# A change to a kernel

A Trainium2 kernel in raw Bass. Each change is traced through the code before it is run; then its result is given, and at the end why.

## The inputs

From the reference program:

~~~python
kernel_name = 'mk_audio_tower_d1_tok_audfeat768_r4_4eade9'
~~~

The reference program's inputs, by name, type and shape:

~~~text
x: float32 [128, 125, 192]
L0_tok_gamma: float32 [192]
L0_tok_beta: float32 [192]
L0_tok_w: float32 [192]
L0_tok_b: float32 [1]
L0_attn_w_qkv: float32 [192, 2304]
L0_attn_w_out: float32 [768, 192]
L0_attn_b_out: float32 [192]
L0_ffn_shared_gate: float32 [192, 384]
L0_ffn_shared_up: float32 [192, 384]
L0_ffn_shared_down: float32 [384, 192]
L0_ffn_routed_gate: float32 [3, 192, 384]
L0_ffn_routed_up: float32 [3, 192, 384]
L0_ffn_routed_down: float32 [3, 384, 192]
L0_ffn_router_w: float32 [192, 3]
L0_ffn_routing_bias: float32 [3]
~~~

## The kernel

This version passes the check below. Parts that the changes do not touch are left out, as marked.

~~~python
from contextlib import ExitStack
import concourse.bass as bass
from concourse import mybir
ALU = mybir.AluOpType
ACT = mybir.ActivationFunctionType
F32 = mybir.dt.float32
F32R = mybir.dt.float32r
I16 = mybir.dt.int16
AX_X = mybir.AxisListType.X
LN_EPS = 1e-5
HEADS = 12
DH = 64
TOPK = 2
class Group:
# ... lines 15 to 21 left out
    def index(self):
        return self.count(1, 0)
def wait(eng, sem, g, per, k):
    v = g.count(per, k)
    if not isinstance(v, int) or v > 0:
        eng.wait_ge(sem, v)
def wait_apart(eng, sem, g, per, k, passed):
    wait(eng, sem, g, per, k)
    eng.sem_inc(passed, 1)
def audio_tower_kernel(nc, x, gamma, beta, tok_w, tok_b, w_qkv, w_out, b_out, sh_gate, sh_up, sh_down,
                       rt_gate, rt_up, rt_down, router_w, routing_bias, out):
    B, N, D = x.shape
    KEEP = int(N * 0.7)
    GB = 4
    NG = B // GB
    TOK = GB * KEEP
    NT = 3
    TT = TOK // NT
    D1 = 128
    D2 = D - D1
    INNER = HEADS * DH
    E = rt_gate.shape[0]
    NE = E + 1
    I = sh_gate.shape[1]
    IC = I // 128
    HC = NE * IC
    QK = 2 * INNER // 128
    OC = INNER // 128
    HU = 4
    UNITS = GB * HEADS // HU
    PH = HEADS // 2
    VH = INNER // 2
    VW = DH + 1
    NPR = QK + 2 * GB
    WC = 3 * INNER + NE * 2 * I
    PIECE = 768
    NPQ = 3 * INNER // PIECE
# ... lines 59 to 61 left out
    PAIRS = [(b, t) for b in range(GB) for t in range(NT)
             if b * KEEP < (t + 1) * TT and (b + 1) * KEEP > t * TT]
    NP = len(PAIRS)
    with ExitStack() as ctx:
        def sb(name, shape, dt=F32):
            return ctx.enter_context(nc.sbuf_tensor(name, shape, dt))
        def sem(name):
            return ctx.enter_context(nc.semaphore(name))
        w_hi = sb("w_hi", [128, 2, WC], F32R)
# ... lines 71 to 77 stand in the diff
        gw = sb("gw", [128, D])
        brow = sb("brow", [128, D])
        wrow = sb("wrow", [128, D])
        bias_o = sb("bias_o", [128, D])
# ... lines 82 to 93 stand in the diff
        h = sb("h", [TT, NT, D])
        hb = sb("hb", [TT, NT, D])
        h2 = sb("h2", [TT, NT, D])
        acc = sb("acc", [TT, NT, D])
        xn = sb("xn", [TT, NT, D])
        xs = sb("xs", [TT, NT, 3 * 128], F32R)
        lst = sb("lst", [TT, NT, 6])
        lmv = sb("lmv", [TT, NT, 2])
        lrs = sb("lrs", [TT, NT])
        xT = sb("xT", [128, 3, TOK], F32R)
        yT = sb("yT", [128, 3, TOK], F32R)
# ... lines 105 to 111 left out
        mx = sb("mx", [KEEP, 2, HU])
        rsum = sb("rsum", [KEEP, 2, HU])
        o = sb("o", [KEEP, GB * PH, 2 * DH])
        hT = sb("hT", [128, HC, TOK])
        th = sb("th", [128, 2, TOK])
# ... lines 117 to 122 stand in the diff
        keep = sb("keep", [TT, NT, E])
        den = sb("den", [TT, NT, 2])
        rden = sb("rden", [TT, NT])
        cw = sb("cw", [TT, NT, E])
# ... lines 127 to 134 stand in the diff
            xt_pe xev_a xev_d prj prj_a prj_d
# ... lines 136 to 145 stand in the diff
        block = ctx.enter_context(nc.Block())
        @block.sync
        def _(sp):
            def bcast(dst, src, done):
                sp.dma_start(dst[:, :], src.partition_broadcast(128)).then_inc(S[done], 16)
# ... lines 151 to 180 left out
            sp.dma_start(score0[:, 1:2], tok_b.partition_broadcast(128)).then_inc(S["ld_const"], 16)
            load_piece(0)
# ... lines 183 to 194 stand in the diff
                             rt_down[e].rearrange("(c p) d -> p c d", p=128)).then_inc(S["ld_small"], 16)
            sp.wait_ge(S["sel"], 2)
            load_x(Group(None, 1))
            for k in range(NPQ, NPW):
# ... lines 199 to 211 left out
            sp.wait_ge(S["st_out"], 16 * NG)
        @block.tensor
        def _(pe):
            mm = nc.tensor.matmul
            def rank_rows(g):
# ... lines 217 to 230 stand in the diff
                    dst = ps[0:TT, 2, t * D:(t + 1) * D] if t < NT - 1 else ps[0:TT, 3, 0:D]
                    for n in mine:
                        last = mm(dst, mask[:, n, :], xt[:, PAIRS[n][0], :], start=(n == mine[0]), stop=(n == mine[-1]))
                    if t >= NT - 2:
                        last.then_inc(S["sel"], 1)
            def to_features(banks, done):
                for k in range(3):
                    for t in range(NT):
                        last = mm(ps[:, banks[k], t * TT:(t + 1) * TT], xs[:, t, 128 * k:128 * (k + 1)].bitcast(F32),
                                  ident[0:TT, 0:TT], start=True, stop=True, is_transpose=True)
                    last.then_inc(done, 1)
            def tokens_to_features(g):
                wait(pe, S["x_hi"], g, 1, 1)
# ... lines 244 to 250 stand in the diff
                    bk = GU0 + n % 4
                    if n < 4:
# ... lines 253 to 259 stand in the diff
                            pe.wait_ge(S["w_his"], k + 1)
                            pe.wait_ge(S["w_los_d"], k + 1)
                    if n < QK:
                        dst = bank(bk, 128, TOK)
# ... lines 264 to 266 left out
                    for k, (hl, wc, xk) in enumerate(TERMS):
                        w = half[hl]
                        if n < QK:
                            last = mm(dst, w[:, wc, 128 * n:128 * (n + 1)], xT[:, xk, :], start=(k == 0), stop=(k == 4))
                        else:
                            c0 = 2 * INNER + VH * f
# ... lines 273 to 284 stand in the diff
                r = DH * (u % 2)
                for i, (b, c) in enumerate(pairs_of(u)):
                    last = mm(ps[0:KEEP, u % 2, i * KEEP:(i + 1) * KEEP], qk[r:r + DH, c, KEEP * b:KEEP * (b + 1)],
                              qk[r:r + DH, QK // 2 + c, KEEP * b:KEEP * (b + 1)], start=True, stop=True)
# ... lines 289 to 297 stand in the diff
                              start=True, stop=True, is_transpose=True)
# ... lines 299 to 304 stand in the diff
                    wait(pe, S["onm"], g, UNITS, u)
                for i, (b, c) in enumerate(pairs_of(u)):
                    last = mm(ps[0:KEEP, 3, i * VW:(i + 1) * VW], pT[:, u % 2, i, :], v1[:, b, 2 * c + u % 2, :],
                              start=True, stop=True)
                last.then_inc(S["pv_pe"], 1)
            def gate_up(g, c, projected):
                if c == 0:
                    wait(pe, S["yev_a"], g, 2, 2)
                    wait(pe, S["yev_d"], g, 1, 1)
                    if g.reg is None and g.off == 0:
# ... lines 315 to 322 stand in the diff
                    wait(pe, S["hts"], g, HC, c - 1)
                e, ic = divmod(c, IC)
                for up in range(2):
                    dst = bank(GU0 + 2 * (c % 2) + up, 128, TOK)
                    c0 = 3 * INNER + e * 2 * I + up * I + 128 * ic
                    for k, (hl, wc, xk) in enumerate(TERMS):
                        last = mm(dst, half[hl][:, wc, c0:c0 + 128], yT[:, xk, :], start=(k == 0), stop=(k == 4))
                    last.then_inc(S["up_pe" if up else "gate_pe"], 1)
            def down(g, n):
                t, pair = divmod(n, 2)
# ... lines 333 to 339 stand in the diff
                    for c in range(IC):
                        ex = 2 * pair + e
                        last = mm(ps[0:TT, GU0 + n % 4, D * e:D * (e + 1)], hT[:, ex * IC + c, TT * t:TT * (t + 1)],
                                  w_down[:, ex, c, :], start=(c == 0), stop=(c == IC - 1))
                last.then_inc(S["dn_pe"], 1)
            def out_to_features(g, c):
# ... lines 346 to 350 left out
                for b in range(GB):
                    last = mm(ps[:, c % 2, KEEP * b:KEEP * (b + 1)], o[:, b * PH + c, :],
                              ident[0:KEEP, 0:KEEP], start=True, stop=True, is_transpose=True)
                last.then_inc(S["ot_pe"], 1)
            def project_out(g, nxt):
                wait(pe, S["oev_a"], g, OC // 2, OC // 2)
                wait(pe, S["oev_d"], g, OC // 2, OC // 2)
# ... lines 358 to 364 stand in the diff
                        last = mm(dst, oT[:, c, TT * t:TT * (t + 1)], w_o[:, c, :], start=(c == 0), stop=(c == OC - 1))
                    if t >= NT - 2:
                        last.then_inc(S["wo_pe"], 1)
# ... lines 368 to 399 stand in the diff
                    if ffn and c + 1 < 2 * NT:
                        down(g + -1, c + 1)
                if nxt:
                    tokens_to_features(g + 1)
# ... lines 404 to 419 stand in the diff
            step(Group(None, NG - 2), True, True, False)
            step(Group(None, NG - 1), True, False, False)
            step(Group(None, NG), True, False, False, attn=False)
        @block.scalar
        def _(act):
            af = nc.scalar.activation
            def split_weights(k):
                loads = sum(3 if m < NPQ else 6 for m in range(k % 2, k + 1, 2))
                act.wait_ge(S[f"ld_w{k % 2}"], 16 * loads)
                af(w_hi[:, :, PIECE * k:PIECE * (k + 1)], stage[:, k % 2, :, :], ACT.Copy).then_inc(S["w_his"], 1)
# ... lines 430 to 435 left out
            def high_part_tokens(g):
                wait(act, S["x_norm"], g, 1, 1)
                wait(act, S["yt_pe"], g + -1, 3, 0)
                af(xs[:, :, 0:D], xn[:, :, :], ACT.Copy).then_inc(S["x_hi"], 1)
            def high_part_experts(g, nxt):
                wait(act, S["y_norm"], g, 1, 1)
# ... lines 442 to 447 stand in the diff
            def projected(g, n):
                wait(act, S["prj"], g, NPR, n + 1)
                if n < QK:
                    af(qk[:, n, :], bank(GU0 + n % 4, 128, TOK), ACT.Copy).then_inc(S["prj_a"], 1)
                else:
                    b, f = divmod(n - QK, 2)
                    af(v1[:, b, f * 6:f * 6 + 6, 0:DH],
                       bank(GU0 + n % 4, KEEP, VH).rearrange("q (a d) -> q a d", d=DH), ACT.Copy).then_inc(S["prj_a"], 1)
# ... lines 456 to 465 left out
            def tanh_gate(g, c):
                wait(act, S["gate_pe"], g, HC, c + 1)
                if c >= 2:
                    wait(act, S["hts"], g, HC, c - 1)
                af(th[:, c % 2, :], bank(GU0 + 2 * (c % 2), 128, TOK), ACT.Tanh, scale=0.5).then_inc(S["tanhs"], 1)
            def out_features(g, c):
                wait(act, S["ot_pe"], g, OC, c + 1)
                af(oT[:, c, :], bank(c % 2, 128, TOK), ACT.Copy).then_inc(S["oev_a"], 1)
            def router_exp(g):
                wait(act, S["rz"], g, 1, 1)
# ... lines 476 to 485 stand in the diff
                    copy_selected(g + 1)
                if attn:
                    out_features(g, 0)
                    out_features(g, 2)
                if nxt:
# ... lines 491 to 518 stand in the diff
            step(first, False, True, True)
            with act.Fori(1, NG - 2) as i:
# ... lines 521 to 525 left out
        def _(dve):
            v = nc.vector
            def split_low(k):
                dve.wait_ge(S["w_his"], k + 1)
                v.tensor_tensor(w_lo[:, :, PIECE * k:PIECE * (k + 1)], stage[:, k % 2, :, :],
                                w_hi[:, :, PIECE * k:PIECE * (k + 1)].bitcast(F32), ALU.subtract).then_inc(S["w_los_d"], 1)
            def score_stats(g):
                wait(dve, S["ld_x"], g, 16, 16)
# ... lines 534 to 553 stand in the diff
                wait(dve, S["f_rank"], g, 2 * GB, 2 * b)
                v.scalar_tensor_tensor(out=junk[:, 1, :], in0=row, scalar=s, in1=earlier[:, :], op0=ALU.is_equal,
                                       op1=ALU.mult, accum_out=rk[:, 1, b:b + 1]).then_inc(S["f_rank"], 1)
            def masks(g):
                wait(dve, S["f_rank"], g, 2 * GB, 2 * GB)
                v.tensor_tensor(rk[:, 2, :], rk[:, 0, :], rk[:, 1, :], ALU.add).then_inc(S["f_rk"], 1)
                wait(dve, S["f_rk"], g, 3, 1)
                v.tensor_scalar(rk[:, 3, :], rk[:, 2, :], float(KEEP), 4096.0, ALU.is_ge, ALU.mult).then_inc(S["f_rk"], 1)
                wait(dve, S["f_rk"], g, 3, 2)
                v.tensor_tensor(rk[:, 3, :], rk[:, 3, :], rk[:, 2, :], ALU.add).then_inc(S["f_rk"], 1)
                wait(dve, S["f_rk"], g, 3, 3)
                wait(dve, S["sel"], g, 2, 0)
                for b in range(GB):
                    mine = [n for n, (c, t) in enumerate(PAIRS) if c == b]
                    a, z_ = mine[0], mine[-1] + 1
                    v.tensor_scalar(mask[:, a:z_, :], place[:, a:z_, :], rk[:, 3, b:b + 1], None,
                                    ALU.is_equal).then_inc(S["f_mask"], 1)
# ... lines 571 to 576 left out
            def normalise(src, g, k, other, split):
# ... lines 578 to 580 left out
                for t in range(NT):
                    last = v.tensor_scalar(xn[:, t, :], src[:, t, :], lmv[:, t, 0:1], lrs[:, t:t + 1],
                                           ALU.subtract, ALU.mult)
                last.then_inc(S[k + "_norm"], 1)
            def features(dst, bk, src, g, done):
                wait(dve, src, g, 3, 2)
                v.tensor_copy(dst[:, 1, :], bank(bk, 128, TOK)).then_inc(done, 1)
            def projected(g, n):
                wait(dve, S["prj"], g, NPR, n + 1)
                if n < QK:
                    v.tensor_copy(qk[:, n, :], bank(GU0 + n % 4, 128, TOK)).then_inc(S["prj_d"], 1)
                else:
# ... lines 593 to 627 stand in the diff
                v.tensor_copy(oT[:, c, :], bank(c % 2, 128, TOK)).then_inc(S["oev_d"], 1)
            def combine(g, n):
                t, pair = divmod(n, 2)
                if n == 0:
                    wait(dve, S["cws"], g, 1, 1)
                    wait(dve, S["st_out"], g, 16, 0)
                wait(dve, S["dn_pe"], g, 2 * NT, n + 1)
                bk = ps[0:TT, GU0 + n % 4, :]
                a = acc[:, t, :]
                def mine(k):
                    wait(dve, S["comb"], g, CS, 4 * t + k)
                if pair == 0:
                    v.tensor_tensor(a, bk[:, 0:D], h2[:, t, :], ALU.add).then_inc(S["comb"], 1)
                    mine(1)
                    v.scalar_tensor_tensor(out=a, in0=bk[:, D:2 * D], scalar=cw[:, t, 0:1], in1=a, op0=ALU.mult,
                                           op1=ALU.add).then_inc(S["comb"], 1)
                else:
                    mine(2)
                    v.scalar_tensor_tensor(out=a, in0=bk[:, 0:D], scalar=cw[:, t, 1:2], in1=a, op0=ALU.mult,
                                           op1=ALU.add).then_inc(S["comb"], 1)
                    mine(3)
                    v.scalar_tensor_tensor(out=a, in0=bk[:, D:2 * D], scalar=cw[:, t, 2:3], in1=a, op0=ALU.mult,
                                           op1=ALU.add).then_inc(S["comb"], 1)
            def residual(g):
                wait(dve, S["hbs"], g, 1, 1)
                wait(dve, S["wo_pe"], g, 2, 1)
                v.tensor_tensor(h2[:, 0:2, :], ps[0:TT, 1, 0:2 * D].rearrange("q (t d) -> q t d", t=2), hb[:, 0:2, :],
                                ALU.add).then_inc(S["h2s"], 1)
# ... lines 656 to 665 stand in the diff
                wait(dve, S["rone"], g, 1, 1)
                v.reciprocal(pr[:, :, :], ez[:, :, :]).then_inc(S["rprob"], 1)
            def router_share(g):
                wait(dve, S["rkeep"], g, 4, 4)
# ... lines 670 to 677 stand in the diff
                        router_share(g + -1)
                    if not attn and s == 0:
# ... lines 680 to 690 stand in the diff
                if nxt:
                    wait(dve, S["hev"], g + 1, 2, 2)
# ... lines 693 to 699 left out
                if ffn:
                    combine(g + -1, 2)
                if attn:
# ... lines 703 to 714 stand in the diff
                    features(xT, 3, S["xt_pe"], g + 1, S["xev_d"])
                if nxt2:
                    score_dots(g + 2)
                if attn:
# ... lines 719 to 738 stand in the diff
                                   op1=ALU.add, accum_out=score0[:, 0:1]).then_inc(S["c_bw"], 1)
# ... lines 740 to 746 stand in the diff
            split_low(0)
            score_dots(first)
            split_low(1)
            dve.wait_ge(S["c_mask"], 2 + NP)
# ... lines 751 to 756 left out
            ln_stats(h, first, "x")
            normalise(h, first, "x", "y", first + -1)
# ... lines 759 to 770 stand in the diff
            step(Group(None, NG - 2), True, True, False)
            step(Group(None, NG - 1), True, False, False)
            step(Group(None, NG), True, False, False, attn=False)
        @block.gpsimd
        def _(pool):
            q = nc.gpsimd
# ... lines 777 to 782 stand in the diff
            pool.wait_ge(S["c_mask"], 1)
            q.affine_select(out=earlier[:, :], in_=earlier[:, :], compare_op=ALU.is_gt, fill=0.0, base=0,
                            pattern=[[-1, N]], channel_multiplier=1).then_inc(S["c_mask"], 1)
            for n, (b, t) in enumerate(PAIRS):
                q.iota(place[:, n, :], pattern=[[1, TT]], base=TT * t - KEEP * b,
# ... lines 788 to 807 stand in the diff
                wait(pool, S[k + "_hi"], g, 1, 1)
                q.tensor_tensor(xs[:, :, D:D + D2], xn[:, :, D1:D], xs[:, :, D1:D].bitcast(F32), ALU.subtract)
                q.tensor_tensor(xs[:, :, 2 * 128:3 * 128], xn[:, :, 0:D1], xs[:, :, 0:D1].bitcast(F32),
                                ALU.subtract).then_inc(S[k + "_lo"], 1)
# ... lines 812 to 822 left out
                q.tensor_tensor(cmp[:, :, 2], p1, p2, ALU.subtract).then_inc(S["rcmp"], 1)
                wait_apart(pool, S["rcmp"], g, 4, 1, S["passed_p"])
                q.tensor_scalar(cmp[:, :, 0:3], cmp[:, :, 0:3], 0.0, None, ALU.is_ge).then_inc(S["rcmp"], 1)
                wait_apart(pool, S["rcmp"], g, 4, 2, S["passed_p"])
                q.tensor_scalar(cmp[:, :, 3:6], cmp[:, :, 0:3], -1.0, 1.0, ALU.mult, ALU.add).then_inc(S["rcmp"], 1)
# ... lines 828 to 830 left out
                q.tensor_tensor(keep[:, :, 2], cmp[:, :, 1], cmp[:, :, 2], ALU.mult).then_inc(S["rcmp"], 1)
                wait_apart(pool, S["rcmp"], g, 4, 4, S["passed_p"])
                q.tensor_scalar(keep[:, :, :], keep[:, :, :], -1.0, 1.0, ALU.mult, ALU.add).then_inc(S["rkeep"], 1)
                wait(pool, S["rkeep"], g, 4, 1)
                q.tensor_tensor(keep[:, :, :], keep[:, :, :], pr[:, :, :], ALU.mult).then_inc(S["rkeep"], 1)
                wait(pool, S["rkeep"], g, 4, 2)
                q.tensor_tensor(den[:, :, 0], keep[:, :, 0], keep[:, :, 1], ALU.add).then_inc(S["rkeep"], 1)
                wait(pool, S["rkeep"], g, 4, 3)
                q.tensor_tensor(den[:, :, 1], den[:, :, 0], keep[:, :, 2], ALU.add).then_inc(S["rkeep"], 1)
# ... lines 840 to 842 left out
            def split_low(k):
                pool.wait_ge(S["w_his"], k + 1)
                q.tensor_tensor(w_lo[:, :, PIECE * k:PIECE * (k + 1)], stage[:, k % 2, :, :],
                                w_hi[:, :, PIECE * k:PIECE * (k + 1)].bitcast(F32), ALU.subtract).then_inc(S["w_los_p"], 1)
            def step(g, ffn, nxt, nxt2, attn=True):
                if ffn:
                    router_pick(g + -1)
                if nxt:
# ... lines 851 to 857 stand in the diff
                    residual_bias(g + 1)
# ... lines 859 to 869 stand in the diff
            step(first, False, True, True)
# ... lines 871 to 890 left out
    for i, (shape, dtype) in enumerate(_OUTS):
# ... lines 892 to 896 left out
~~~

## The check

Each version is built for the chip and then run in the instruction-level simulator with its race detector on. The run must end, and the outputs must be finite and agree with the reference within bounds. A version can fail by a data race, a semaphore race, a deadlock, NaN or inf, wrong values, a read of memory that it has not written, or a refusal by the build. The simulator fills memory that was never written with NaN and refuses most reads of bytes that still belong to an earlier tile.

## Change 1, to the kernel above

~~~diff
--- before.py
+++ after.py
@@ -71,7 +71,7 @@
         w_lo = sb("w_lo", [128, 2, WC], F32R)
         w_down = sb("w_down", [128, NE, IC, D])
         w_o = sb("w_o", [128, OC, D])
-        w_router = sb("w_router", [128, 2, E])
+        w_router = sb("w_router", [128, E, D])
         ident = sb("ident", [128, 128])
         earlier = sb("earlier", [N, N])
         place = sb("place", [N, NP, TT], I16)
@@ -82,12 +82,14 @@
         bias_r = sb("bias_r", [128, E])
         score0 = sb("score0", [128, 2])
         neg_half = sb("neg_half", [128, GB])
+        eps = sb("eps", [128, GB])
         xt = sb("xt", [N, GB, D])
         xc = sb("xc", [N, GB, D])
         bst = sb("bst", [N, GB, 6])
         mv = sb("mv", [N, GB, 2])
         rstd = sb("rstd", [N, GB])
-        score = sb("score", [N, 2, GB])
+        neg_mean = sb("neg_mean", [N, GB])
+        score = sb("score", [N, 3, GB])
         junk = sb("junk", [N, 2, N])
         rk = sb("rk", [N, 4, GB])
         mask = sb("mask", [N, NP, TT])
@@ -117,6 +119,7 @@
         stage = hT[:, :, :].rearrange("p c n -> p (c n)")[:, 0:4 * PIECE].rearrange(
             "p (r a n) -> p r a n", r=2, a=2)
         z = sb("z", [TT, NT, E])
+        rjunk = sb("rjunk", [TT, E, D])
         ez = sb("ez", [TT, NT, E])
         pr = sb("pr", [TT, NT, E])
         cmp = sb("cmp", [TT, NT, 6])
@@ -127,8 +130,8 @@
         ps = ctx.enter_context(nc.psum_tensor("ps", [128, 8, 512], F32))
         GU0 = 4
         names = """ld_const ld_bias ld_w0 ld_w1 ld_x st_out ld_small
-            c_ident c_mask c_ones c_neg c_gw c_bw c_s0 w_his w_los_d w_los_p
-            f_bn f_aggr f_eps f_rstd f_xc f_dot f_score f_bc f_rank f_rk f_mask
+            c_ident c_mask c_ones c_neg c_gw c_bw c_s0 c_rw w_his w_los_d w_los_p
+            f_bn f_aggr f_negmu f_eps f_rstd f_xc f_dot f_scale f_score f_bc f_rank f_rk f_mask
             sel hev hbs
             x_bn x_aggr x_eps x_rstd x_norm x_hi x_lo
             y_bn y_aggr y_eps y_rstd y_norm y_hi y_lo
@@ -136,10 +139,16 @@
             s_pe smax ssub sexp t_pe pte pv_pe orec onm ot_pe oev_a oev_d wo_pe h2s
             yt_pe yev_a yev_d gate_pe up_pe tanhs silus hts dn_pe comb
             passed_d passed_p
-            rt_pe rz rexp rone rprob rcmp rkeep rden_s cws""".split()
+            rdot rz rexp rone rprob rcmp rkeep rden_s cws""".split()
         S = {n: sem("s_" + n) for n in names}
         def bank(k, parts, cols):
             return ps[0:parts, k, 0:cols]
+        DVE_OUT = [n for n in range(NPR) if n % 4 == 3]
+        ACT_OUT = [n for n in range(NPR) if n % 4 != 3]
+        def copied(eng, g, n):
+            d, a = sum(m <= n for m in DVE_OUT), sum(m <= n for m in ACT_OUT)
+            wait(eng, S["prj_a"], g, len(ACT_OUT), a)
+            wait(eng, S["prj_d"], g, len(DVE_OUT), d)
         TERMS = [("lo", 0, 0), ("hi", 0, 2), ("lo", 1, 1), ("hi", 1, 1), ("hi", 0, 0)]
         half = {"hi": w_hi, "lo": w_lo}
         CS = 4 * NT
@@ -183,12 +192,11 @@
             load_piece(1)
             bcast(bias_o, b_out, "ld_bias")
             bcast(bias_r, routing_bias, "ld_bias")
+            sp.dma_start(rjunk[:, :, :].rearrange("q e d -> q (e d)"),
+                         router_w.rearrange("d e -> (d e)").partition_broadcast(TT)).then_inc(S["ld_bias"], 16)
             for k in range(2, NPQ):
                 load_piece(k)
             sp.dma_start(w_o[:, :, :], w_out.rearrange("(c p) d -> p c d", p=128)).then_inc(S["ld_small"], 16)
-            sp.dma_start(w_router[:, 0, :], router_w[0:D1, :]).then_inc(S["ld_small"], 16)
-            sp.dma_start(w_router[0:D2, 1, :], router_w[D1:D, :]).then_inc(S["ld_small"], 16)
-            sp.dma_start(w_router[D2:2 * D2, 1, :], router_w[D1:D, :]).then_inc(S["ld_small"], 16)
             sp.dma_start(w_down[:, 0, :, :], sh_down.rearrange("(c p) d -> p c d", p=128)).then_inc(S["ld_small"], 16)
             for e in range(E):
                 sp.dma_start(w_down[:, e + 1, :, :],
@@ -217,14 +225,15 @@
                 wait(pe, S["f_score"], g, 1, 1)
                 wait(pe, S["xev_d"], g + -1, 1, 1)
                 for b in range(GB):
-                    last = mm(ps[0:N, 3, b * N:(b + 1) * N], score[:, 1, b:b + 1].to_broadcast([N, N]),
+                    last = mm(ps[0:N, 3, b * N:(b + 1) * N], score[:, 2, b:b + 1].to_broadcast([N, N]),
                               ident[0:N, 0:N], start=True, stop=True, is_transpose=True)
                 last.then_inc(S["f_bc"], 1)
-            def select(g):
-                wait(pe, S["f_mask"], g, GB, GB)
-                wait(pe, S["ld_x"], g, 16, 16)
-                wait(pe, S["pte"], g, UNITS, 0)
-                for t in range(NT):
+            def select(g, tiles):
+                if 0 in tiles:
+                    wait(pe, S["f_mask"], g, GB, GB)
+                    wait(pe, S["ld_x"], g, 16, 16)
+                    wait(pe, S["pte"], g, UNITS, 0)
+                for t in tiles:
                     if t == NT - 1:
                         wait(pe, S["onm"], g, UNITS, 0)
                     mine = [n for n, (b, u) in enumerate(PAIRS) if u == t]
@@ -244,7 +253,7 @@
                 wait(pe, S["x_lo"], g, 1, 1)
                 wait(pe, S["oev_a"], g, OC // 2, 0)
                 to_features((2, 3, 0), S["xt_pe"])
-            def project(g, rows):
+            def project(g, rows, experts):
                 wait(pe, S["xev_a"], g, 2, 2)
                 wait(pe, S["xev_d"], g, 1, 1)
                 for n in range(NPR):
@@ -253,7 +262,10 @@
                         wait(pe, S["comb"], g + -2, CS, CS)
                     else:
                         m = n - 4
-                        wait(pe, S["prj_a" if m % 2 == 0 else "prj_d"], g, NPR // 2, m // 2 + 1)
+                        if m in DVE_OUT:
+                            wait(pe, S["prj_d"], g, len(DVE_OUT), DVE_OUT.index(m) + 1)
+                        else:
+                            wait(pe, S["prj_a"], g, len(ACT_OUT), ACT_OUT.index(m) + 1)
                     if g.reg is None and g.off == 0:
                         k = min(n * 128 // PIECE, NPQ - 1)
                         if n in (0, PIECE // 128, QK):
@@ -273,12 +285,14 @@
                             last = mm(dst, xT[:, xk, KEEP * b:KEEP * (b + 1)], w[:, wc, c0:c0 + VH],
                                       start=(k == 0), stop=(k == 4))
                     last.then_inc(S["prj"], 1)
-                    if n == 5 and rows is not None:
+                    if n == 6 and rows is not None:
                         rank_rows(rows)
+                    if n == 15 and experts is not None:
+                        experts_to_features(experts)
             def scores(g, u):
                 if u == 0:
-                    wait(pe, S["prj_a"], g, NPR // 2, NPR // 2)
-                    wait(pe, S["prj_d"], g, NPR // 2, NPR // 2)
+                    copied(pe, g, QK - 1)
+                    wait(pe, S["yev_d"], g + -1, 1, 1)
                     wait(pe, S["yev_a"], g + -1, 2, 2)
                 if u >= 2:
                     wait(pe, S["ssub"], g, UNITS, u - 1)
@@ -289,9 +303,7 @@
                 last.then_inc(S["s_pe"], 1)
             def transpose_p(g, u):
                 wait(pe, S["sexp"], g, UNITS, u + 1)
-                if u == 0:
-                    wait(pe, S["rz"], g + -1, 1, 1)
-                else:
+                if u > 0:
                     wait(pe, S["pte"], g, UNITS, u)
                 for k in range(HU):
                     last = mm(ps[0:KEEP, 2, k * KEEP:(k + 1) * KEEP], p[:, u % 2, k, :], ident[0:KEEP, 0:KEEP],
@@ -299,6 +311,8 @@
                 last.then_inc(S["t_pe"], 1)
             def weigh_v(g, u, ranked=False):
                 wait(pe, S["pte"], g, UNITS, u + 1)
+                if u == 0:
+                    copied(pe, g, NPR - 1)
                 if u == 0 and ranked:
                     wait(pe, S["f_rank"], g + 1, 2 * GB, 2 * GB)
                 if u > 0:
@@ -315,8 +329,7 @@
                         pe.wait_ge(S["w_his"], NPW)
                         pe.wait_ge(S["w_los_p"], NPW - NPQ)
                 if c == 0 and projected:
-                    wait(pe, S["prj_a"], g + 1, NPR // 2, NPR // 2)
-                    wait(pe, S["prj_d"], g + 1, NPR // 2, NPR // 2)
+                    copied(pe, g + 1, NPR - 1)
                 if c == 0 and not projected:
                     wait(pe, S["comb"], g, CS, 0)
                 if c >= 2:
@@ -333,7 +346,7 @@
                 if n == 0:
                     wait(pe, S["hts"], g, HC, HC)
                     if g.reg is None and g.off == 0:
-                        pe.wait_ge(S["ld_small"], 16 * (4 + NE))
+                        pe.wait_ge(S["ld_small"], 16 * (1 + NE))
                 if n >= 4:
                     wait(pe, S["comb"], g, CS, 2 * (n - 3))
                 for e in range(2):
@@ -358,7 +371,7 @@
                 if nxt:
                     wait(pe, S["xev_a"], g + 1, 2, 1)
                 if g.reg is None and g.off == 0:
-                    pe.wait_ge(S["ld_small"], 16 * (4 + NE))
+                    pe.wait_ge(S["ld_small"], 16 * (1 + NE))
                 for t in range(NT):
                     dst = ps[0:TT, 1, t * D:(t + 1) * D] if t < NT - 1 else ps[0:TT, 2, 0:D]
                     for c in range(OC):
@@ -368,32 +381,25 @@
             def experts_to_features(g):
                 wait(pe, S["y_hi"], g, 1, 1)
                 wait(pe, S["y_lo"], g, 1, 1)
-                to_features((0, 2, 1), S["yt_pe"])
-            def router(g):
-                wait(pe, S["yev_a"], g, 2, 2)
-                wait(pe, S["yev_d"], g, 1, 1)
-                for t in range(NT):
-                    for k, (yk, wk) in enumerate(((2, 0), (1, 1), (0, 0))):
-                        last = mm(ps[0:TT, 2, 4 * t:4 * t + E],
-                                  yT[:, yk, TT * t:TT * (t + 1)].bitcast(F32),
-                                  w_router[:, wk, :], start=(k == 0), stop=(k == 2))
-                last.then_inc(S["rt_pe"], 1)
+                to_features((2, 0, 1), S["yt_pe"])
             def step(g, ffn, nxt, nxt2, attn=True):
                 for s in range(UNITS + 1):
                     if attn and s < UNITS:
                         scores(g, s)
-                    if ffn and s < UNITS:
-                        gate_up(g + -1, s, attn)
+                    if ffn and s >= 1:
+                        gate_up(g + -1, s - 1, attn)
                     if attn and s >= 1:
                         transpose_p(g, s - 1)
                     if attn and s >= 2:
                         weigh_v(g, s - 2, nxt)
+                if nxt:
+                    select(g + 1, range(NT - 1))
+                if attn:
+                    weigh_v(g, UNITS - 1)
                 if ffn:
                     down(g + -1, 0)
-                if attn:
-                    weigh_v(g, UNITS - 1)
-                if nxt:
-                    select(g + 1)
+                if nxt:
+                    select(g + 1, [NT - 1])
                 for c in range(OC):
                     if attn:
                         out_to_features(g, c)
@@ -404,16 +410,15 @@
                 if attn:
                     project_out(g, nxt)
                 if nxt:
-                    project(g + 1, g + 2 if nxt2 else None)
-                if attn:
+                    project(g + 1, g + 2 if nxt2 else None, g)
+                elif attn:
                     experts_to_features(g)
-                    router(g)
             pe.wait_ge(S["c_ident"], 2)
             first = Group(None)
             rank_rows(first)
-            select(first)
+            select(first, range(NT))
             tokens_to_features(first)
-            project(first, first + 1)
+            project(first, first + 1, None)
             step(first, False, True, True)
             with pe.Fori(1, NG - 2) as i:
                 step(Group(i), True, True, True)
@@ -442,6 +447,11 @@
                 if nxt:
                     wait(act, S["xt_pe"], g + 1, 3, 3)
                 af(xs[:, :, 0:D], xn[:, :, :], ACT.Copy).then_inc(S["y_hi"], 1)
+            def centre(g):
+                wait(act, S["f_negmu"], g, 1, 1)
+                wait(act, S["f_dot"], g, GB, 0)
+                for b in range(GB):
+                    af(xc[:, b, :], xt[:, b, :], ACT.Identity, bias=neg_mean[:, b:b + 1]).then_inc(S["f_xc"], 1)
             def features(dst, k, bk, src, g, done):
                 wait(act, src, g, 3, k + 1)
                 af(dst[:, k, :], bank(bk, 128, TOK), ACT.Copy).then_inc(done, 1)
@@ -476,10 +486,10 @@
                 af(ez[:, :, :], z[:, :, :], ACT.Exp, scale=-1.0).then_inc(S["rexp"], 1)
             def step(g, ffn, nxt, nxt2, attn=True):
                 for s in range(UNITS + 1):
+                    if ffn and s >= 1:
+                        tanh_gate(g + -1, s - 1)
                     if attn and s < UNITS:
                         exponentials(g, s)
-                    if ffn and s < UNITS:
-                        tanh_gate(g + -1, s)
                     if attn and s >= 1:
                         copy_pT(g, s - 1)
                 if nxt:
@@ -491,28 +501,37 @@
                     high_part_tokens(g + 1)
                 if attn:
                     out_features(g, 4)
+                if nxt2:
+                    centre(g + 2)
                 if nxt:
                     features(xT, 0, 2, S["xt_pe"], g + 1, S["xev_a"])
                     features(xT, 2, 0, S["xt_pe"], g + 1, S["xev_a"])
-                    for n in range(0, 6, 2):
+                    for n in ACT_OUT[0:5]:
                         projected(g + 1, n)
                 if attn:
                     high_part_experts(g, nxt)
                 if nxt:
-                    for n in range(6, NPR, 2):
+                    for n in ACT_OUT[5:12]:
                         projected(g + 1, n)
                 if attn:
-                    features(yT, 0, 0, S["yt_pe"], g, S["yev_a"])
+                    features(yT, 0, 2, S["yt_pe"], g, S["yev_a"])
                     features(yT, 2, 1, S["yt_pe"], g, S["yev_a"])
+                if nxt:
+                    for n in ACT_OUT[12:]:
+                        projected(g + 1, n)
+                if attn:
                     router_exp(g)
             first = Group(None)
-            for k in range(NPQ):
+            split_weights(0)
+            centre(first)
+            for k in range(1, NPQ):
                 split_weights(k)
             copy_selected(first)
             high_part_tokens(first)
+            centre(first + 1)
             features(xT, 0, 2, S["xt_pe"], first, S["xev_a"])
             features(xT, 2, 0, S["xt_pe"], first, S["xev_a"])
-            for n in range(0, NPR, 2):
+            for n in ACT_OUT:
                 projected(first, n)
             for k in range(NPQ, NPW):
                 split_weights(k)
@@ -534,20 +553,26 @@
                 for b in range(GB):
                     v.bn_stats(bst[:, b, :], xt[:, b, :]).then_inc(S["f_bn"], 1)
                 wait(dve, S["f_bn"], g, GB, GB)
-                wait_apart(dve, S["f_xc"], g, GB, 0, S["passed_d"])
+                wait_apart(dve, S["f_eps"], g, 1, 0, S["passed_d"])
                 for b in range(GB):
                     v.bn_aggr(mv[:, b, :], bst[:, b, :]).then_inc(S["f_aggr"], 1)
+                wait(dve, S["f_aggr"], g, GB, GB)
+                wait(dve, S["f_xc"], g, GB, 0)
+                v.tensor_scalar(neg_mean[:, :], mv[:, :, 0], -1.0, None, ALU.mult).then_inc(S["f_negmu"], 1)
             def score_dots(g):
                 for b in range(GB):
                     wait(dve, S["f_xc"], g, GB, b + 1)
                     v.tensor_tensor_reduce(out=xc[:, b, :], in0=xc[:, b, :], in1=gw[0:N, :], scale=1.0, scalar=0.0,
                                            op0=ALU.mult, op1=ALU.add, accum_out=score[:, 0, b:b + 1]).then_inc(S["f_dot"], 1)
                 wait(dve, S["f_dot"], g, GB, GB)
-                v.tensor_scalar(score[:, 1, :], score[:, 0, :], score0[0:N, 0:1], None, ALU.add).then_inc(S["f_score"], 1)
+                wait(dve, S["f_rstd"], g, 1, 1)
+                v.tensor_tensor(score[:, 1, :], score[:, 0, :], rstd[:, :], ALU.mult).then_inc(S["f_scale"], 1)
+                wait(dve, S["f_scale"], g, 1, 1)
+                v.tensor_scalar(score[:, 2, :], score[:, 1, :], score0[0:N, 0:1], None, ALU.add).then_inc(S["f_score"], 1)
             def rank(g, b):
                 wait(dve, S["f_bc"], g, 1, 1)
                 row = ps[0:N, 3, b * N:(b + 1) * N]
-                s = score[:, 1, b:b + 1]
+                s = score[:, 2, b:b + 1]
                 wait(dve, S["f_rank"], g, 2 * GB, 2 * b - 1)
                 v.tensor_scalar(junk[:, 0, :], row, s, None, ALU.is_gt, ALU.add,
                                 accum_out=rk[:, 0, b:b + 1]).then_inc(S["f_rank"], 1)
@@ -593,35 +618,40 @@
                     b, f = divmod(n - QK, 2)
                     v.tensor_copy(v1[:, b, f * 6:f * 6 + 6, 0:DH],
                                   bank(GU0 + n % 4, KEEP, VH).rearrange("q (a d) -> q a d", d=DH)).then_inc(S["prj_d"], 1)
+            def row_max(g, u):
+                wait(dve, S["s_pe"], g, UNITS, u + 1)
+                v.tensor_reduce(mx[:, u % 2, :], bank(u % 2, KEEP, HU * KEEP).rearrange("q (a m) -> q a m", a=HU),
+                                AX_X, ALU.max).then_inc(S["smax"], 1)
             def shift_scores(g, u):
-                s = bank(u % 2, KEEP, HU * KEEP).rearrange("q (a m) -> q a m", a=HU)
-                m = mx[:, u % 2, :]
-                wait(dve, S["s_pe"], g, UNITS, u + 1)
-                v.tensor_reduce(m, s, AX_X, ALU.max).then_inc(S["smax"], 1)
                 wait(dve, S["smax"], g, UNITS, u + 1)
                 if u >= 2:
                     wait(dve, S["t_pe"], g, UNITS, u - 1)
-                v.tensor_tensor(p[:, u % 2, :, :], s, m.unsqueeze(2).to_broadcast([KEEP, HU, KEEP]),
+                v.tensor_tensor(p[:, u % 2, :, :], bank(u % 2, KEEP, HU * KEEP).rearrange("q (a m) -> q a m", a=HU),
+                                mx[:, u % 2, :].unsqueeze(2).to_broadcast([KEEP, HU, KEEP]),
                                 ALU.subtract).then_inc(S["ssub"], 1)
-            def normalise_out(g, u):
+            def row_sums(g, u):
                 wait(dve, S["pv_pe"], g, UNITS, u + 1)
                 s = bank(3, KEEP, HU * VW).rearrange("q (a d) -> q a d", a=HU)
-                r = rsum[:, u % 2, :]
-                v.reciprocal(r, s[:, :, DH]).then_inc(S["orec"], 1)
+                v.reciprocal(rsum[:, u % 2, :], s[:, :, DH]).then_inc(S["orec"], 1)
+            def normalise_out(g, u):
+                s = bank(3, KEEP, HU * VW).rearrange("q (a d) -> q a d", a=HU)
                 wait(dve, S["orec"], g, UNITS, u + 1)
                 if u == 0:
                     wait(dve, S["ot_pe"], g, OC, 0)
                 k = HU * (u // 2)
-                v.tensor_tensor(o[:, k:k + HU, DH * (u % 2):DH * (u % 2 + 1)], s[:, :, 0:DH], r.unsqueeze(2).to_broadcast([KEEP, HU, DH]),
+                v.tensor_tensor(o[:, k:k + HU, DH * (u % 2):DH * (u % 2 + 1)], s[:, :, 0:DH],
+                                rsum[:, u % 2, :].unsqueeze(2).to_broadcast([KEEP, HU, DH]),
                                 ALU.mult).then_inc(S["onm"], 1)
-            def hidden(g, c):
+            def gated(g, c):
                 wait(dve, S["tanhs"], g, HC, c + 1)
                 t = th[:, c % 2, :]
                 v.scalar_tensor_tensor(out=t, in0=t, scalar=1.0, in1=bank(GU0 + 2 * (c % 2), 128, TOK), op0=ALU.add,
                                        op1=ALU.mult).then_inc(S["silus"], 1)
+            def hidden(g, c):
                 wait(dve, S["silus"], g, HC, c + 1)
                 wait(dve, S["up_pe"], g, HC, c + 1)
-                v.scalar_tensor_tensor(out=hT[:, c, :], in0=t, scalar=0.5, in1=bank(GU0 + 2 * (c % 2) + 1, 128, TOK),
+                v.scalar_tensor_tensor(out=hT[:, c, :], in0=th[:, c % 2, :], scalar=0.5,
+                                       in1=bank(GU0 + 2 * (c % 2) + 1, 128, TOK),
                                        op0=ALU.mult, op1=ALU.mult).then_inc(S["hts"], 1)
             def out_features(g, c):
                 wait(dve, S["ot_pe"], g, OC, c + 1)
@@ -656,10 +686,19 @@
                 wait(dve, S["wo_pe"], g, 2, 2)
                 v.tensor_tensor(h2[:, 2, :], ps[0:TT, 2, 0:D], hb[:, 2, :], ALU.add).then_inc(S["h2s"], 1)
                 wait(dve, S["h2s"], g, 2, 2)
+            def router_dots(g, t):
+                if t == 0:
+                    wait(dve, S["y_norm"], g, 1, 1)
+                for e in range(E):
+                    n = t * E + e
+                    wait(dve, S["rdot"], g, E * NT, n - E + 1)
+                    v.tensor_tensor_reduce(out=rjunk[:, e, :], in0=xn[:, t, :], in1=w_router[0:TT, e, :], scale=1.0,
+                                           scalar=0.0, op0=ALU.mult, op1=ALU.add,
+                                           accum_out=z[:, t, e:e + 1]).then_inc(S["rdot"], 1)
             def router_logits(g):
-                wait(dve, S["rt_pe"], g, 1, 1)
-                v.tensor_tensor(z[:, :, :], ps[0:TT, 2, 0:4 * NT].rearrange("q (t e) -> q t e", e=4)[:, :, 0:E],
-                                bias_r[0:TT, :].unsqueeze(1).to_broadcast([TT, NT, E]), ALU.add).then_inc(S["rz"], 1)
+                wait(dve, S["rdot"], g, E * NT, E * NT)
+                v.tensor_tensor(z[:, :, :], z[:, :, :], bias_r[0:TT, :].unsqueeze(1).to_broadcast([TT, NT, E]),
+                                ALU.add).then_inc(S["rz"], 1)
             def router_probs(g):
                 wait(dve, S["rexp"], g, 1, 1)
                 v.tensor_scalar(ez[:, :, :], ez[:, :, :], 1.0, None, ALU.add).then_inc(S["rone"], 1)
@@ -670,8 +709,6 @@
                 v.reciprocal(rden[:, :], den[:, :, 1]).then_inc(S["rden_s"], 1)
             def step(g, ffn, nxt, nxt2, attn=True):
                 for s in range(UNITS + 1):
-                    if attn and s < UNITS:
-                        shift_scores(g, s)
                     if attn and s == 1 and (g.reg is not None or g.off > 0):
                         router_probs(g + -1)
                     if attn and s == 4 and (g.reg is not None or g.off > 0):
@@ -680,11 +717,27 @@
                         router_probs(g + -1)
                         router_share(g + -1)
                     if attn and s >= 3:
+                        row_sums(g, s - 3)
+                    if ffn and s >= 2:
+                        gated(g + -1, s - 2)
+                    if attn and s >= 3:
                         normalise_out(g, s - 3)
-                    if ffn and s < UNITS:
-                        hidden(g + -1, s)
+                    if attn and s < UNITS:
+                        row_max(g, s)
+                    if ffn and s >= 2:
+                        hidden(g + -1, s - 2)
+                    if attn and s < UNITS:
+                        shift_scores(g, s)
+                if attn:
+                    row_sums(g, UNITS - 2)
+                if ffn:
+                    gated(g + -1, HC - 1)
                 if attn:
                     normalise_out(g, UNITS - 2)
+                if ffn:
+                    hidden(g + -1, HC - 1)
+                if attn:
+                    row_sums(g, UNITS - 1)
                     normalise_out(g, UNITS - 1)
                 if ffn:
                     combine(g + -1, 0)
@@ -703,12 +756,12 @@
                     out_features(g, 3)
                 if ffn:
                     combine(g + -1, 3)
+                if ffn:
+                    combine(g + -1, 4)
+                if attn:
+                    out_features(g, 5)
                 if nxt2:
                     score_stats(g + 2)
-                if ffn:
-                    combine(g + -1, 4)
-                if attn:
-                    out_features(g, 5)
                 if ffn:
                     combine(g + -1, 5)
                 if nxt:
@@ -719,20 +772,33 @@
                     residual(g)
                     ln_stats(h2, g, "y")
                 if nxt:
-                    projected(g + 1, 1)
                     projected(g + 1, 3)
                 if attn:
                     normalise(h2, g, "y", "x", g + 1 if nxt else g)
-                if nxt:
-                    for n in range(5, NPR, 2):
-                        projected(g + 1, n)
-                        if nxt2 and n in (7, 9, 11, 13):
-                            rank(g + 2, (n - 7) // 2)
-                        if nxt2 and n == 15:
-                            masks(g + 2)
-                if attn:
-                    features(yT, 2, S["yt_pe"], g, S["yev_d"])
+                    router_dots(g, 0)
+                    router_dots(g, 1)
+                if nxt:
+                    projected(g + 1, 7)
+                if attn:
+                    router_dots(g, 2)
+                if nxt2:
+                    rank(g + 2, 0)
+                    rank(g + 2, 1)
+                if nxt:
+                    projected(g + 1, 11)
+                if attn:
                     router_logits(g)
+                if nxt2:
+                    rank(g + 2, 2)
+                    rank(g + 2, 3)
+                if nxt:
+                    projected(g + 1, 15)
+                if attn:
+                    features(yT, 0, S["yt_pe"], g, S["yev_d"])
+                if nxt2:
+                    masks(g + 2)
+                if nxt:
+                    projected(g + 1, 19)
             dve.wait_ge(S["ld_const"], 16 * 4)
             v.tensor_tensor(gw[:, :], gw[:, :], wrow[:, :], ALU.mult).then_inc(S["c_gw"], 1)
             v.tensor_tensor_reduce(out=brow[:, :], in0=brow[:, :], in1=wrow[:, :], scale=1.0, scalar=0.0, op0=ALU.mult,
@@ -740,7 +806,11 @@
             dve.wait_ge(S["c_bw"], 1)
             v.tensor_tensor(score0[:, 0:1], score0[:, 0:1], score0[:, 1:2], ALU.add).then_inc(S["c_s0"], 1)
             first = Group(None)
-            dve.wait_ge(S["ld_bias"], 32)
+            dve.wait_ge(S["ld_bias"], 48)
+            for e in range(E):
+                v.tensor_copy(w_router[0:TT, e, :], rjunk[:, :, :].rearrange("q e d -> q (e d)")
+                              .rearrange("q (d e) -> q d e", e=E)[:, :, e]).then_inc(S["c_rw"], 1)
+            dve.wait_ge(S["c_rw"], E)
             dve.wait_ge(S["c_gw"], 1)
             dve.wait_ge(S["c_s0"], 1)
             score_stats(first)
@@ -759,12 +829,12 @@
             score_stats(first + 1)
             features(xT, 3, S["xt_pe"], first, S["xev_d"])
             score_dots(first + 1)
-            for n in range(1, NPR, 2):
+            for n in DVE_OUT:
                 projected(first, n)
-                if n in (7, 9, 11, 13):
-                    rank(first + 1, (n - 7) // 2)
-                if n == 15:
-                    masks(first + 1)
+                if n == 11:
+                    for b in range(GB):
+                        rank(first + 1, b)
+            masks(first + 1)
             step(first, False, True, True)
             with dve.Fori(1, NG - 2) as i:
                 step(Group(i), True, True, True)
@@ -777,6 +847,7 @@
             q.memset(ident[:, :], 0.0).then_inc(S["c_ident"], 1)
             q.memset(earlier[:, :], 1.0).then_inc(S["c_mask"], 1)
             q.memset(neg_half[:, :], -0.5).then_inc(S["c_neg"], 1)
+            q.memset(eps[:, :], LN_EPS).then_inc(S["c_neg"], 1)
             pool.wait_ge(S["c_ident"], 1)
             q.affine_select(out=ident[:, :], in_=ident[:, :], compare_op=ALU.not_equal, fill=1.0, base=0,
                             pattern=[[-1, 128]], channel_multiplier=1).then_inc(S["c_ident"], 1)
@@ -788,20 +859,16 @@
                        channel_multiplier=0).then_inc(S["c_mask"], 1)
             for b in range(GB):
                 q.memset(v1[:, b, :, DH], 1.0).then_inc(S["c_ones"], 1)
-            pool.wait_ge(S["c_neg"], 1)
-            def score_norm(g):
-                wait_apart(pool, S["f_aggr"], g, GB, GB, S["passed_p"])
-                q.tensor_scalar(rstd[:, :], mv[:, :, 1], LN_EPS, None, ALU.add).then_inc(S["f_eps"], 1)
+            pool.wait_ge(S["c_neg"], 2)
+            def score_rstd(g):
+                wait(pool, S["f_aggr"], g, GB, GB)
+                wait(pool, S["f_scale"], g, 1, 0)
+                q.tensor_tensor(rstd[:, :], mv[:, :, 1], eps[0:N, 0:GB], ALU.add).then_inc(S["f_eps"], 1)
                 wait(pool, S["f_eps"], g, 1, 1)
                 q.tensor_tensor(rstd[:, :], rstd[:, :], neg_half[0:N, 0:GB], ALU.pow).then_inc(S["f_rstd"], 1)
-                wait(pool, S["f_rstd"], g, 1, 1)
-                wait_apart(pool, S["f_dot"], g, GB, 0, S["passed_p"])
-                for b in range(GB):
-                    q.tensor_scalar(xc[:, b, :], xt[:, b, :], mv[:, b, 0:1], rstd[:, b:b + 1], ALU.subtract,
-                                    ALU.mult).then_inc(S["f_xc"], 1)
             def ln_rstd(g, k):
-                wait_apart(pool, S[k + "_aggr"], g, NT, NT, S["passed_p"])
-                q.tensor_scalar(lrs[:, :], lmv[:, :, 1], LN_EPS, None, ALU.add).then_inc(S[k + "_eps"], 1)
+                wait(pool, S[k + "_aggr"], g, NT, NT)
+                q.tensor_tensor(lrs[:, :], lmv[:, :, 1], eps[0:TT, 0:NT], ALU.add).then_inc(S[k + "_eps"], 1)
                 wait(pool, S[k + "_eps"], g, 1, 1)
                 q.tensor_tensor(lrs[:, :], lrs[:, :], neg_half[0:TT, 0:NT], ALU.pow).then_inc(S[k + "_rstd"], 1)
             def low_part(g, k):
@@ -851,7 +918,7 @@
                     ln_rstd(g + 1, "x")
                     low_part(g + 1, "x")
                 if nxt2:
-                    score_norm(g + 2)
+                    score_rstd(g + 2)
                 if attn:
                     ln_rstd(g, "y")
                 if nxt:
@@ -859,11 +926,11 @@
                 if attn:
                     low_part(g, "y")
             first = Group(None)
-            score_norm(first)
-            pool.wait_ge(S["ld_bias"], 32)
+            score_rstd(first)
+            pool.wait_ge(S["ld_bias"], 48)
             ln_rstd(first, "x")
             low_part(first, "x")
-            score_norm(first + 1)
+            score_rstd(first + 1)
             residual_bias(first)
             for k in range(NPQ, NPW):
                 split_low(k)
~~~

### Trace

1. Inventory, in diff order.
- Buffers: `w_router` becomes [128, E, D]. `eps`, `neg_mean` and `rjunk` are new. `score` gains a third row.
- Semaphores: `c_rw`, `f_negmu`, `f_scale` and `rdot` appear; `rt_pe` goes. `DVE_OUT`/`ACT_OUT` and `copied` redefine the `prj_a`/`prj_d` counts.
- SP: three `ld_small` loads become one `ld_bias` load into `rjunk`.
- PE: `select` is split, `rank_rows` moves to n==6, and `experts_to_features` moves into `project` at n==15 with banks (2, 0, 1). `router` is removed, `gate_up` is one trip later, `down(0)` moves.
- ACT: `centre` writes `xc`; tanh is one trip later; the copies are regrouped.
- DVE: `neg_mean`, the scaled score, split softmax/gating helpers, `router_dots`, a new tail order.
- Pool: `eps` memset, `score_rstd`, and `tensor_tensor` in place of `tensor_scalar` for the epsilon add.

2. Sizes. `xs[:, :, D:D + D2]` ends where 2·128 begins, so D=192 and D2=64. `cw` has three columns used, so E=3 and NE=4. UNITS=12, QK=12, NPR=20, OC=6. `gate_up` over UNITS filling HC makes HC=12 and IC=3. `w_router` grows to 2304 bytes and `rjunk` adds 2304, about 4.6 KiB more per partition. The total cannot be formed because declarations are left out; w_hi and w_lo are 43,008 bytes each, and the other printed tensors are far smaller.

3. Router weights. Are they laid out correctly? The DMA writes flat d·3+e into `rjunk`. The DVE view `(d e)` indexed at e takes element d·3+e, so `w_router[0:TT, e, d]` is the intended weight. `ld_bias` now has three DMAs, and both printed waits are 48, the full total. `dve.wait_ge(S["c_rw"], E)` orders the copies before `rjunk` is reused. `ld_small` now carries w_o, sh_down and three experts: 5 loads, equal to 1+NE.

4. Projection counts. DVE_OUT is 3, 7, 11, 15, 19 and ACT_OUT holds the other 15. Bank 7 always goes to DVE. For n=7, m=3 waits `prj_d` 1; for n=10, m=6 has ACT index 5 and waits 6; for n=19, m=15 waits `prj_d` 4. `copied(pe, g, QK - 1)` gives d=3, a=9, covering all of qk. `v1` is covered by `copied(pe, g, NPR - 1)` in `weigh_v` at u==0, and `gate_up` c==0 asks for all twenty. Per-group totals match the copies on both engines, including the first group.

5. Does `experts_to_features` inside `project` close a cycle? PE reaches n=15 once DVE has copied 11. DVE before that does `projected` 3, normalise, dots, `projected` 7, ranks 0 and 1. The ranks need `f_bc`, issued by PE after n=6, and that needs `score_dots(g + 2)`, earlier in DVE. ACT copies 0, 1, 2, 4, 5, then needs `y_norm`, which DVE gives after `projected` 3 alone. ACT then copies 6 to 14, so PE reaches 15. `y_lo` needs pool after `y_hi`. PE emits `yt_pe`; DVE has copied 15 before its `features`, so n=19 can proceed, and 16 to 18 need only 12 to 14. No cycle appears.

6. PSUM banks of the transposes. Bank 2 held h2's third tile and bank 1 the first two; both are read by `residual` before `y_norm`. Bank 0 held xT's third part, covered by `xev_a` 2 at the start of `project`. Readers: ACT k=0 from bank 2 waits 1, DVE from bank 0 waits 2, ACT k=2 from bank 1 waits 3, matching the write order. The removed `rz` wait in `transpose_p` guarded bank 2. `scores` u=0 now waits `yev_d` 1 and `yev_a` 2, on the same PE stream before it; matmuls complete in program order, as the Trainium skill's TensorE page says.

7. Attention loop, middle trip s=5. PE: scores 5, gate_up 4 (needs hts 3, so hidden 2, done by DVE at s=4), transpose 4, weigh 3. ACT: tanh 4, exp 5, copy 4. DVE: row_sums 2, gated 3, normalise_out 2, row_max 5, hidden 3, shift 5. Each DVE operand from another engine comes from s=4 except scores 5, which need only ssub 4. At s=12, `gate_up` 11 needs hts 10, given by DVE at s=11. After the loop, gated 11 and hidden 11 complete HC before `down(0)`. At s=0 and 1 the FFN guards match `s - 1` and `s - 2`.
   `mx` reuse: row_max(u) follows `s_pe` u+1, itself behind ssub u−1. `rsum` reuse is behind onm u through `pv_pe`. `th` reuse waits hts c−1.

8. Split `select`. Tiles 0 and 1 write bank 2 after all `pte`; tile 2 writes bank 3 after all `onm`, and `weigh_v(11)` precedes it. `sel` still gets two increments, at t=1 and t=2. The body of `copy_selected` is left out; its increments keep their order and number.

9. Score path. `centre` waits `f_negmu` and the earlier `f_dot`; `neg_mean` is rewritten only after the previous `f_xc`. `mv` is rewritten after the previous `f_eps`; its `neg_mean` reader finished before `f_xc`, which `score_dots` awaited. `rstd` is rewritten after `f_scale`, and DVE awaits `f_rstd` before using it. xt's reload follows `sel`, which follows mask, rank, dots and therefore `f_xc`. The score equals (x−mean)·gw·rstd plus the constant, the same quantity. PE and `rank` both read row 2.
   At start, ACT does split 0, then `centre(first)`; DVE reaches `score_stats(first)` before `split_low(0)`, so neither blocks. `centre(first + 1)` follows `high_part_tokens(first)`, and DVE's `score_stats(first + 1)` needs only earlier work and the load after `sel` 2.
   In a step, `score_stats` moves after combine 4 and `out_features` 5. ACT has already done `out_features` 4, and `down` 4 needs combine 0 only.

10. Router dots. `n - E + 1` orders rjunk rewrites: n=3 waits 1; n=0 of the next group waits 9g−2, the completion of op 6, the last writer of slot 0. `z` is rewritten only after `router_probs` of the previous group awaited `rexp`. `router_logits` awaits all 9. xn at that moment is the y normalisation, awaited through `y_norm`; the next xn writer is later on DVE. All operands sit in SBUF.

11. Ends. In step NG−1, `elif attn` runs the transposes; step NG−2 passes `g` as experts with no rank. Step NG keeps FFN trips 0 to 11. Pool's `c_neg` waits 2, both memsets; `eps[0:TT, 0:NT]` fits its four columns.

12. Weighing: no count, order or layout broke. The riskiest new access is `experts_to_features` reusing banks 0 to 2 mid-projection; the `yev_d`/`yev_a` waits in `scores` and the `xev_a` wait in `project` close it. Left-out lines in SP and `copy_selected` leave some doubt. A pass is expected.

Verdict before the run: it passes the check (chance of passing: 83 in 100).

### Result

The version passed the check.

## Why change 1 passed

A near version failed with a data race:

~~~text
RaceCondition: Single-core race (core 0)
READ(xn) without proper synchronization with prior op WRITE(xn) which is DVE instruction #183, but this READ is only synchronized with DVE instructions through #181.
Prior Instruction I-3724 : DVE TensorScalarPtr wait:S[s_x_lo]>=2 out=[dt.float32@xn_set:[[576, 116], [1, 192]]] in=[dt.float32@h2_set:[[576, 116], [1, 192]], dt.float32@lmv_set:[[6, 116], [1, 1]], dt.float32@lrs_set:[[3, 116], [1, 1]]] op0=AluOpType.subtract reverse0=False op1=AluOpType.mult reverse1=False apply_transpose=False is_tensor_scalar_addr=False is_scalar_tensor_tensor=False is_tensor_tensor_scan=False negate_second_output=False 
[cut]
~~~

From that version to this one:

~~~diff
--- before.py
+++ after.py
@@ -688,4 +688,6 @@
                 wait(dve, S["h2s"], g, 2, 2)
             def router_dots(g, t):
+                if t == 0:
+                    wait(dve, S["y_norm"], g, 1, 1)
                 for e in range(E):
                     n = t * E + e
~~~

The new `router_dots` makes DVE read `xn` straight after `normalise(h2, g, "y", ...)` on DVE wrote it. `normalise` writes three tiles and only the last carries `then_inc(S["y_norm"], 1)`. The code keeps this right with `wait(dve, S["y_norm"], g, 1, 1)` at `t == 0`, ahead of the dots; `router_dots(g, 1)` and `router_dots(g, 2)` follow on the same queue.

The near version differs only by lacking those two lines. Its message names a write of `xn` from `h2`, `lmv` and `lrs`, DVE #183, and a read ordered only through #181. The reader is not named; likely it is the first `tensor_tensor_reduce` with `in0=xn[:, t, :]`.

The rule is that queue order alone does not order a DVE read after a DVE write. The message applies it. The Trainium skill's VectorE page also says the DRAIN does not make a same-engine read-after-write safe, but reports that one intervening DVE op removes the staleness it measured. Here two tile writes stand between the first tile's write and its read, so harm on a chip is unclear, not run. In the kernel before the change `xn` had no such DVE reader; the printed ACT readers wait for `x_norm` or `y_norm` and the printed Pool reader for `x_hi` or `y_hi`.

The trace in hindsight. The forecast was right. Step 10 decided it: "awaited through `y_norm`" is the very line the near version lacks, though step 12 ranked another access as riskiest. Step 2 is false in "about 4.6 KiB more": `w_router` adds 2280 bytes, `rjunk` 2304, and `eps`, `neg_mean` and `score` 16 each, 4632 in all, about 4.5 KiB. The other counts hold on recounting. The pass settles for the simulator the doubts left by step 2's unformed space total and by step 8's unseen `copy_selected` body, as well as step 5's finding of no cycle.

To carry over. When a change adds a Vector-engine read of a buffer that the Vector engine itself has just written, check that a wait that covers the last write, directly or through another engine that waited for it, or an explicit drain precedes the read on the Vector engine, even when other engines already wait on that write's semaphore.
